# A change to a kernel

A Trainium2 kernel in Tile for eight cores. Each change is traced through the code before it is run; then its result is given, and at the end why.

## The inputs

From the reference program:

~~~python
kernel_name = 'mk_macaron_d1_jaxref_r8_fdc018'
_drawn_inputs = setup_float32
def setup_float32(seed: int=0):
    np.random.seed(seed)
    _w = jnp.asarray
    def _L0_attn_setup():
        import jax, jax.numpy as jnp
        import numpy as np
        D_MODEL = 256
        N_HEADS = 16
        HEAD_DIM = D_MODEL // N_HEADS
        key = jax.random.key(0)
        ks = jax.random.split(key, 5)
        b, l, d = (2, 256, D_MODEL)
        x = jax.random.normal(ks[0], (b, l, d), dtype=jnp.float32)
        s_qkv = 1.0 / np.sqrt(d)
        W_qkv = jax.random.uniform(ks[1], (3 * d, d), dtype=jnp.float32, minval=-s_qkv, maxval=s_qkv)
        b_qkv = jax.random.uniform(ks[2], (3 * d,), dtype=jnp.float32, minval=-s_qkv, maxval=s_qkv)
        W_out = jax.random.uniform(ks[3], (d, d), dtype=jnp.float32, minval=-s_qkv, maxval=s_qkv)
        b_out = jax.random.uniform(ks[4], (d,), dtype=jnp.float32, minval=-s_qkv, maxval=s_qkv)
        return {'x': x, 'W_qkv': W_qkv, 'b_qkv': b_qkv, 'W_out': W_out, 'b_out': b_out}
    _L0_attn_in = _L0_attn_setup()
    def _L0_ffn_setup():
        import jax, jax.numpy as jnp
        import numpy as np
        HIDDEN = 256
        N_EXPERTS = 8
        N_SHARED = 2
        TOP_K = 2
        MOE_FF = 176
        SHARED_FF = N_SHARED * MOE_FF
        SCALE = 2.5
        BATCH, SEQ = (2, 128)
        key = jax.random.key(0)
        ks = jax.random.split(key, 8)
        s = 0.02
        return {'hidden_states': jax.random.normal(ks[0], (BATCH, SEQ, HIDDEN), jnp.float32), 'gate_w': jax.random.normal(ks[1], (N_EXPERTS, HIDDEN), jnp.float32) * s, 'shared_wg': jax.random.normal(ks[2], (SHARED_FF, HIDDEN), jnp.float32) * s, 'shared_wu': jax.random.normal(ks[3], (SHARED_FF, HIDDEN), jnp.float32) * s, 'shared_wd': jax.random.normal(ks[4], (HIDDEN, SHARED_FF), jnp.float32) * s, 'exp_wg': jax.random.normal(ks[5], (N_EXPERTS, MOE_FF, HIDDEN), jnp.float32) * s, 'exp_wu': jax.random.normal(ks[6], (N_EXPERTS, MOE_FF, HIDDEN), jnp.float32) * s, 'exp_wd': jax.random.normal(ks[7], (N_EXPERTS, HIDDEN, MOE_FF), jnp.float32) * s}
    _L0_ffn_in = _L0_ffn_setup()
    _d = {'L0_attn_x': _L0_attn_in['x'], 'L0_attn_W_qkv': _L0_attn_in['W_qkv'], 'L0_attn_b_qkv': _L0_attn_in['b_qkv'], 'L0_attn_W_out': _L0_attn_in['W_out'], 'L0_attn_b_out': _L0_attn_in['b_out'], 'L0_ffn_gate_w': _L0_ffn_in['gate_w'], 'L0_ffn_shared_wg': _L0_ffn_in['shared_wg'], 'L0_ffn_shared_wu': _L0_ffn_in['shared_wu'], 'L0_ffn_shared_wd': _L0_ffn_in['shared_wd'], 'L0_ffn_exp_wg': _L0_ffn_in['exp_wg'], 'L0_ffn_exp_wu': _L0_ffn_in['exp_wu'], 'L0_ffn_exp_wd': _L0_ffn_in['exp_wd']}
    _x0 = _d['L0_attn_x']
    _d['L0_attn_x'] = jax.random.normal(jax.random.fold_in(jax.random.key(0), 1), (4, 1024, 256), dtype=_x0.dtype)
    del _x0
    return _d
def setup_float32(seed=0):
    import zlib
    import numpy as np
    out = dict(_drawn_inputs(seed))
    spreads = {}
    factors = {'L0_ffn_shared_wg': 2.873,
     'L0_ffn_shared_wu': 2.839,
     'L0_ffn_shared_wd': 2.84,
     'L0_ffn_gate_w': 3.099,
     'L0_ffn_exp_wg': 2.689}
    for name, (base, spread) in spreads.items():
        noise = np.random.default_rng([zlib.crc32(name.encode()), seed]).standard_normal(out[name].shape)
        drawn = base * np.exp(spread * noise) if base else spread * noise
        out[name] = jnp.asarray(drawn.astype(out[name].dtype))
    for name, factor in factors.items():
        out[name] = (out[name] * factor).astype(out[name].dtype)
    return out
def setup_inputs():
    return {k: jnp.asarray(v).astype(jnp.bfloat16) for k, v in setup_float32(0).items()}
~~~

## The kernel

This version passes the check below.

~~~python
import contextlib
import numpy as np
import ml_dtypes
from concourse import bass, mybir
from concourse.libnrt import (
    TRN2_NUM_CORES_PER_NODE,
    PhysicalAddress,
    get_dma_mask_from_physical,
    logical_to_physical_core_id,
)
NODE = TRN2_NUM_CORES_PER_NODE
F32 = mybir.dt.float32
BF16 = mybir.dt.bfloat16
ACT = mybir.ActivationFunctionType
ALU = mybir.AluOpType
POOL = mybir.EngineType.Pool
D = 256
T = 512
TT = 4
NE = 8
EF = 176
SF = 352
FE = NE * EF
FF = FE + SF
NF = 14
NH = 16
HD = 16
VA = HD + 1
EPS = 1e-5
KW = 2 * 4 * 128
VW = 4 * NH * VA
def input_shard_spec():
    return {"L0_attn_x": (("core_a", "core_b"), None, None)}
def _phys(arm, r):
    return logical_to_physical_core_id(arm.logical - arm.logical % 8 + r, arm.node_id_4, trn_type="TRN2")
def _send(cc, arm, dst_rank, dst, src, sem):
    d = _phys(arm, dst_rank)
    pa = PhysicalAddress.from_phys(d)
    mask = get_dma_mask_from_physical(_phys(arm, arm.logical % 8), d)
    cc.remote_dma(dst, src, remote_sem=sem, pid=pa.pnc, routing_id=pa.rid, dma_engine_mask=mask)
    return bin(mask).count("1")
def _total_at_0(arm):
    return sum(bin(get_dma_mask_from_physical(_phys(arm, r), _phys(arm, 0))).count("1") for r in range(8))
def kernel(tc, ins, outs):
    nc = tc.nc
    x_d = ins["L0_attn_x"]
    out_d = outs[0]
    ar = np.arange(128)
    big = np.float32(3e38)
    k32 = ar[:, None] % 32
    q32 = np.arange(32)[None, :]
    m_le = np.where(k32 <= q32, big, 0.0)
    m_lt = np.where(k32 < q32, big, 0.0)
    sel_np = np.zeros((128, 128), np.float32)
    for e in range(NE):
        sel_np[e, e * 16:(e + 1) * 16] = 1.0
    ca_np = np.concatenate([np.eye(128), m_le, sel_np], axis=1).astype(ml_dtypes.bfloat16)
    mk_np = np.stack([m_lt, m_le]).astype(ml_dtypes.bfloat16)
    cf_np = np.zeros((128, 10), np.float32)
    for h in range(4):
        cf_np[(ar % 64) // 16 == h, h] = 1.0
        cf_np[ar // 32 == h, 4 + h] = 1.0
    cf_np[:64, 8] = 0.25
    cf_np[64:, 9] = 0.25
    kk = (np.arange(4)[:, None, None] * 32 + np.zeros((1, 4, 1)) + np.arange(32)[None, None, :]).reshape(1, 512)
    md_np = np.full((2, 7, 128, 512), -1e30, np.float32)
    md_np[:, 0:3] = big
    md_np[0, 3] = np.where(kk < ar[:, None], big, -1e30)
    md_np[1, 3] = np.where(kk <= ar[:, None], big, -1e30)
    md_d = nc.inline_tensor(np.ascontiguousarray(md_np.astype(ml_dtypes.bfloat16)), name="md_const")
    ca_d = nc.inline_tensor(np.ascontiguousarray(ca_np), name="ca_const")
    mk_d = nc.inline_tensor(np.ascontiguousarray(mk_np), name="mk_const")
    cf_d = nc.inline_tensor(cf_np, name="cf_const")
    with (
        tc.sbuf_pool(name="const", bufs=1) as cp,
        tc.sbuf_pool(name="work", bufs=2) as wp,
        tc.psum_pool(name="ps", bufs=2) as pp,
        tc.manual_schedule(engines={POOL, mybir.EngineType.SP}),
        tc.tile_pool(name="dram", bufs=1, space=bass.MemoryType.DRAM) as dp,
    ):
        gates = {}
        last_act = [None]
        safe_path = [False]
        def after_gate(name):
            if safe_path[0]:
                return contextlib.nullcontext()
            return tc.issue_after(gates[name].ins) if name in gates else contextlib.nullcontext()
        def switch_table(name, table):
            with tc.issue_after(last_act[0].ins):
                gates[name] = nc.scalar.preload_act_table_set(table)
        def act_exp(out, in_):
            with after_gate("exp"):
                last_act[0] = nc.scalar.activation(out=out, in_=in_, func=ACT.Exp)
        def ps_g():
            return pp.tile([128, 2, 256], F32, name="pg", tag="pg", bufs=2, offset=0)
        def ps_u():
            return pp.tile([128, 2, 256], F32, name="pu", tag="pu", bufs=3, offset=4096)
        def ps_po():
            return pp.tile([128, 2, D], F32, name="po", tag="po", bufs=1, offset=10240)
        def ps_s():
            return pp.tile([128, 1024], F32, name="sp", tag="sp", bufs=2, offset=0)
        def ps_o():
            return pp.tile([128, NH, VA], F32, name="og", tag="og", bufs=2, offset=8192)
        def ps_m(shape, dt=F32):
            return pp.tile(shape, dt, name="pm", tag="pm", bufs=2, offset=12288)
        pid = nc.sync.partition_id()
        par = pid % 2
        nc.scalar.preload_act_table_set("silu_and_others")
        x0 = cp.tile([128, TT, D], BF16, name="x0")
        xv = x_d[0].rearrange("(t p two) d -> two p t d", two=2, p=128)
        nc.sync.dma_start(out=x0[:], in_=xv[bass.ds(par, 1)].rearrange("o p t d -> (o p) t d"))
        ca = cp.tile([128, 288], BF16, name="ca")
        nc.scalar.dma_start(out=ca[:], in_=ca_d[:, :])
        ident = ca[:, 0:128]
        mown = ca[:, 128:160]
        sell = ca[:, 160:288]
        gw = cp.tile([16, D], BF16, name="gw")
        nc.vector.memset(gw[:], 0.0)
        nc.scalar.dma_start(out=gw[0:NE, :], in_=ins["L0_ffn_gate_w"][:, :])
        cf = cp.tile([128, 10], F32, name="cf")
        nc.scalar.dma_start(out=cf[:], in_=cf_d[:, :])
        mask4, maskv, halfm = cf[:, 0:4], cf[:, 4:8], cf[:, 8:10]
        bcol = cp.tile([128, 6], BF16, name="bcol")
        nc.scalar.dma_start(out=bcol[:], in_=ins["L0_attn_b_qkv"][:].rearrange("(j p) -> p j", p=128))
        bo = cp.tile([128, D], BF16, name="bo")
        nc.scalar.dma_start(out=bo[:], in_=ins["L0_attn_b_out"][:].partition_broadcast(128))
        wdn = cp.tile([128, 2, FE], BF16, name="wdn", tag="wdn")
        wdp = cp.tile([128, 2, NF * 128], BF16, name="wdp", tag="wdp")
        wgT = cp.tile([128, 2, NF * 128], BF16, name="wgT")
        wuT = cp.tile([128, 2, NF * 128], BF16, name="wuT")
        for w in (wdp, wgT, wuT):
            nc.vector.memset(w[:, :, FF:NF * 128], 0.0)
        gwT = cp.tile([128, 2, 16], BF16, name="gwT")
        nc.sync.dma_start_transpose(out=wgT[:, :, FE:FF], in_=ins["L0_ffn_shared_wg"][:, :])
        nc.sync.dma_start_transpose(out=gwT[:], in_=gw[:])
        nc.sync.dma_start_transpose(out=wuT[:, :, FE:FF], in_=ins["L0_ffn_shared_wu"][:, :])
        eg = ins["L0_ffn_exp_wg"].rearrange("e f d -> (e f) d")
        eu = ins["L0_ffn_exp_wu"].rearrange("e f d -> (e f) d")
        for a, b in ((0, 3 * EF), (3 * EF, FE)):
            nc.sync.dma_start_transpose(out=wgT[:, :, a:b], in_=eg[a:b, :])
            nc.sync.dma_start_transpose(out=wuT[:, :, a:b], in_=eu[a:b, :])
        for dt in range(2):
            nc.sync.dma_start(
                out=wdn[:, dt, :].rearrange("p (e f) -> p e f", e=NE),
                in_=ins["L0_ffn_exp_wd"][:, dt * 128:(dt + 1) * 128, :].rearrange("e p f -> p e f"),
            )
        nc.sync.dma_start(
            out=wdp[:, :, FE:FF], in_=ins["L0_ffn_shared_wd"].rearrange("(j p) f -> p j f", p=128)
        )
        wqT = cp.tile([128, 2, 768], BF16, name="wqT")
        nc.sync.dma_start_transpose(out=wqT[:], in_=ins["L0_attn_W_qkv"][:, :])
        wdT = cp.tile([128, NF, D], BF16, name="wdT")
        wgL = cp.tile([128, 2, 3, 128], BF16, name="wgL")
        wuL = cp.tile([128, 2, 3, 128], BF16, name="wuL")
        for dt in range(2):
            v = wdn[:, dt, :].rearrange("p (e f) -> p e f", e=NE)
            nc.vector.tensor_copy(
                out=wdp[:, dt, 0:1024].rearrange("p (e c) -> p e c", e=NE), in_=v[:, :, 0:128]
            )
            nc.vector.tensor_copy(
                out=wdp[:, dt, 1024:FE].rearrange("p (j e c) -> p e j c", j=3, e=NE),
                in_=v[:, :, 128:EF].rearrange("p e (j c) -> p e j c", j=3),
            )
        for dt in range(2):
            nc.sync.dma_start_transpose(out=wdT[:, :, dt * 128:(dt + 1) * 128], in_=wdp[:, dt, :])
        woT = cp.tile([128, 2, D], BF16, name="woT")
        nc.sync.dma_start_transpose(out=woT[:], in_=ins["L0_attn_W_out"][:, :])
        mpar = cp.tile([128, 32], BF16, name="mpar")
        nc.sync.dma_start(out=mpar[:], in_=mk_d[bass.ds(par, 1)].rearrange("o p t -> (o p) t"))
        mhalf = cp.tile([128, 2], F32, name="mhalf")
        nc.gpsimd.memset(mhalf[:], -0.5)
        euler = cp.tile([128, TT, 2], F32, name="euler")
        nc.gpsimd.memset(euler[:], float(np.e))
        m8r = cp.tile([128, TT, 8], F32, name="m8r")
        wpad = cp.tile([128, TT, 128], BF16, name="wpad")
        nc.gpsimd.memset(wpad[:], 0.0)
        nc.gpsimd.memset(m8r[:], 3.0e38)
        kv = [cp.tile([128, KW + VW], BF16, name=f"kv{t}") for t in range(TT)]
        kvp = [cp.tile([128, KW + VW], BF16, name=f"kvp{t}") for t in range(TT)]
        pd = [cp.tile([128, 4, 4, 128], BF16, name=f"pd{i}") for i in range(2)]
        def kbd(b):
            return b[:, 0:KW].rearrange("p (j k h c) -> p j k h c", j=2, k=4, h=4)
        def vbd(b):
            return b[:, KW:KW + VW].rearrange("p (k h e) -> p k h e", k=16, h=4)
        def ln_stats(xt, t):
            st = wp.tile([128, 6], F32, name="st")
            mv = wp.tile([128, 2], F32, name="mv", bufs=4)
            rs = wp.tile([128, 1], F32, name="rs", bufs=4)
            nc.vector.bn_stats(out=st[:], in_=xt[:, t, :])
            nc.vector.bn_aggr(out=mv[:], in_=st[:])
            nc.vector.tensor_scalar(out=rs[:], in0=mv[:, 1:2], scalar1=EPS, scalar2=None, op0=ALU.add)
            nc.gpsimd.tensor_tensor(out=rs[:], in0=rs[:], in1=mhalf[:, 0:1], op=ALU.pow)
            return mv, rs
        def layernorm_tile(xt, t, dst, stats, copy=None):
            mv, rs = stats
            xn = wp.tile([128, D], BF16, name="xn")
            nc.vector.tensor_scalar(
                out=xn[:], in0=xt[:, t, :], scalar1=mv[:, 0:1], scalar2=rs[:], op0=ALU.subtract, op1=ALU.mult
            )
            tp = ps_m([128, 2, 128], BF16)
            for k in range(2):
                nc.tensor.transpose(tp[:, k, :], xn[:, k * 128:(k + 1) * 128], ident)
            if copy == "act":
                nc.scalar.activation(out=dst, in_=tp[:], func=ACT.Copy)
            else:
                nc.vector.tensor_copy(out=dst, in_=tp[:])
        def router_a(xT, ts, lp=None):
            n = len(ts)
            lg = ps_m([128, n, 16])
            for i, t in enumerate(ts):
                for k in range(2):
                    nc.tensor.matmul(
                        lg[:, i, :], lhsT=xT[:, k, t * 128:(t + 1) * 128], rhs=gwT[:, k, :],
                        start=(k == 0), stop=(k == 1),
                    )
            lgs = wp.tile([128, n, NE], F32, name="lgs")
            m8 = wp.tile([128, n, 8], F32, name="m8")
            sg = wp.tile([128, n, 2], F32, name="sg")
            rep = wp.tile([128, n, NE], F32, name="rep")
            isel = wp.tile([128, n, NE], F32, name="isel")
            is1 = wp.tile([128, n, NE], F32, name="is1")
            nc.vector.tensor_copy(out=lgs[:], in_=lg[:, :, 0:NE])
            for i in range(n):
                nc.vector.max(out=m8[:, i, :], in_=lgs[:, i, :])
            ng = wp.tile([128, n, 2], F32, name="ng")
            nc.vector.tensor_scalar(out=ng[:], in0=m8[:, :, 0:2], scalar1=-1.0, scalar2=None, op0=ALU.mult)
            nc.gpsimd.tensor_tensor(out=sg[:], in0=euler[:, 0:n, :], in1=ng[:], op=ALU.pow)
            nc.vector.tensor_copy(out=m8r[:, ts[0]:ts[0] + n, 0:2], in_=m8[:, :, 0:2])
            for i, t in enumerate(ts):
                nc.vector.match_replace(
                    out=rep[:, i, :], in_to_replace=m8r[:, t, :], in_values=lgs[:, i, :], imm_value=-3.0e38
                )
            nc.vector.tensor_tensor(out=isel[:], in0=lgs[:], in1=rep[:], op=ALU.not_equal)
            nc.vector.tensor_tensor(
                out=is1[:], in0=lgs[:], in1=m8[:, :, 0:1].broadcast_to([128, n, NE]), op=ALU.is_equal
            )
            return sg, isel, is1
        def router_b(ts, r):
            n = len(ts)
            sg, isel, is1 = r
            nc.vector.tensor_scalar(out=sg[:], in0=sg[:], scalar1=1.0, scalar2=None, op0=ALU.add)
            nc.vector.reciprocal(out=sg[:], in_=sg[:])
            sm = wp.tile([128, n, 1], F32, name="sm")
            nc.vector.scalar_tensor_tensor(
                out=sm[:], in0=sg[:, :, 0:1], scalar=1e-20, in1=sg[:, :, 1:2], op0=ALU.add, op1=ALU.add
            )
            nc.vector.reciprocal(out=sm[:], in_=sm[:])
            w2 = wp.tile([128, n, 2], F32, name="w2")
            nc.vector.scalar_tensor_tensor(
                out=w2[:], in0=sg[:], scalar=2.5, in1=sm[:].broadcast_to([128, n, 2]), op0=ALU.mult, op1=ALU.mult
            )
            dw = wp.tile([128, n, 1], F32, name="dw")
            nc.vector.tensor_tensor(out=dw[:], in0=w2[:, :, 0:1], in1=w2[:, :, 1:2], op=ALU.subtract)
            wv = wp.tile([128, n, NE], F32, name="wv")
            nc.vector.tensor_tensor(out=wv[:], in0=is1[:], in1=dw[:].broadcast_to([128, n, NE]), op=ALU.mult)
            nc.vector.tensor_tensor(
                out=wv[:], in0=wv[:], in1=w2[:, :, 1:2].broadcast_to([128, n, NE]), op=ALU.add
            )
            nc.vector.tensor_tensor(out=wpad[:, ts[0]:ts[0] + n, 0:NE], in0=wv[:], in1=isel[:], op=ALU.mult)
        def weights_bcast(ts, wball=None):
            n = len(ts) * 128
            tw = ps_m([128, n], BF16)
            for i, t in enumerate(ts):
                nc.tensor.transpose(tw[:, i * 128:(i + 1) * 128], wpad[:, t, :], ident)
            wT = wp.tile([128, n], BF16, name="wT")
            nc.vector.tensor_copy(out=wT[:], in_=tw[:])
            scr = dp.tile([NE, n], BF16, name="scr", tag=f"scr{n}", bufs=2)
            nc.sync.dma_start(out=scr[:], in_=wT[0:NE, :])
            if wball is None:
                wball = cp.tile([128, 9, n], BF16, name=f"wball{n}", tag=f"wball{n}", bufs=2 if n > 128 else 1)
            nc.sync.dma_start(
                out=wball[:, 0:8, :], in_=scr[:].rearrange("e t -> (e t)").partition_broadcast(128)
            )
            wl = ps_m([128, n])
            nc.tensor.matmul(wl[:], lhsT=sell, rhs=wT[:], start=True, stop=True)
            nc.vector.tensor_copy(out=wball[:, 8, :], in_=wl[:])
            return wball
        def weights_pe(ts, wball=None):
            n = len(ts) * 128
            wr = wp.tile([128, len(ts), NE, 16], BF16, name="wr")
            nc.vector.tensor_copy(
                out=wr[:], in_=wpad[:, ts[0]:ts[0] + len(ts), 0:NE].unsqueeze(3).broadcast_to(
                    [128, len(ts), NE, 16]
                )
            )
            if wball is None:
                wball = cp.tile([128, 9, n], BF16, name=f"wball{n}", tag=f"wball{n}", bufs=2 if n > 128 else 1)
            for e0 in range(0, 9, 2):
                es = list(range(e0, min(e0 + 2, 9)))
                wps = ps_m([128, 2, n])
                for j, e in enumerate(es):
                    for i, t in enumerate(ts):
                        lhsT = wpad[:, t, e:e + 1].broadcast_to([128, 128]) if e < 8 else wr[:, i].rearrange(
                            "p e c -> p (e c)"
                        )
                        nc.tensor.matmul(
                            wps[:, j, i * 128:(i + 1) * 128], lhsT=lhsT, rhs=ident, start=True, stop=True
                        )
                nc.scalar.activation(out=wball[:, e0:e0 + len(es), :], in_=wps[:, 0:len(es), :], func=ACT.Copy)
            return wball
        PAIRS = [(11, 12), (13, 0), (1, 2), (3, 4), (5, 6), (7, 8), (9, 10)]
        NP = len(PAIRS)
        def lhs_up(w, wl, k, f):
            if f < 8:
                return w[:, k, f * EF:f * EF + 128]
            if f < 11:
                return wl[:, k, f - 8, :]
            return w[:, k, FE + (f - 11) * 128:FE + (f - 10) * 128]
        def up(xT, hf, p, h):
            g, u = ps_g(), ps_u()
            for ps, w, wl in ((g, wgT, wgL), (u, wuT, wuL)):
                for i, f in enumerate(PAIRS[p]):
                    for k in range(2):
                        nc.tensor.matmul(
                            ps[:, i, :], lhsT=lhs_up(w, wl, k, f), rhs=xT[:, k, hf * 256:(hf + 1) * 256],
                            start=(k == 0), stop=(k == 1), skip_group_check=True,
                        )
            s = wp.tile([128, 2, 256], BF16, name="s", bufs=3)
            with after_gate("silu"):
                silu = nc.scalar.activation(out=s[:], in_=g[:], func=ACT.Silu)
            if not safe_path[0]:
                last_act[0] = silu
            nc.vector.tensor_tensor(out=h[:, 2 * p:2 * p + 2, :], in0=u[:], in1=s[:], op=ALU.mult)
        def gate(h, p, wball):
            if p == 0:
                return
            if p == 1:
                ho, wo = h[:, 3, :], wball[:, 0, :]
            elif p == 6:
                ho, wo = h[:, 12:14, :], wball[:, 8:9, :].broadcast_to([128, 2, 256])
            else:
                ho, wo = h[:, 2 * p:2 * p + 2, :], wball[:, 2 * p - 3:2 * p - 1, :]
            nc.vector.tensor_tensor(out=ho, in0=ho, in1=wo, op=ALU.mult)
        def down(h, p, po):
            for t in range(2):
                for i, f in enumerate(PAIRS[p]):
                    nc.tensor.matmul(
                        po[:, t, :], lhsT=h[:, 2 * p + i, t * 128:(t + 1) * 128], rhs=wdT[:, f, :],
                        start=(p == 0 and i == 0 and t == 0), stop=(p == NP - 1 and i == 1),
                        skip_group_check=True,
                    )
        def new_h():
            return cp.tile([128, NF, 256], BF16, name="h", tag="h", bufs=2)
        xnT = cp.tile([128, 2, T], BF16, name="xnT")
        sts = [ln_stats(x0, t) for t in range(TT)]
        for t in range(TT):
            layernorm_tile(x0, t, xnT[:, :, t * 128:(t + 1) * 128], sts[t], copy="act")
        x1 = cp.tile([128, TT, D], F32, name="x1")
        x1b = cp.tile([128, TT, D], F32, name="x1b")
        x2 = cp.tile([128, TT, D], F32, name="x2")
        xaT = cp.tile([128, 2, T], BF16, name="xaT")
        xcT = cp.tile([128, 2, T], BF16, name="xcT")
        qpad = cp.tile([128, 2, 2, T], BF16, name="qpad")
        cvec = cp.tile([128, D], F32, name="cvec")
        bq = cp.tile([128, 6], F32, name="bq")
        bqh = cp.tile([128, 2, 2], F32, name="bqh")
        hA, hB = new_h(), new_h()
        ALLT = list(range(TT))
        rt = router_a(xnT, ALLT)
        up(xnT, 0, 0, hA)
        router_b(ALLT, rt)
        wb1all = cp.tile([128, 9, T], BF16, name="wb1all", tag="wball")
        wbA, wbB = wb1all[:, :, 0:256], wb1all[:, :, 256:512]
        weights_pe([0, 1], wbA)
        weights_bcast([2, 3], wbB)
        up(xnT, 0, 1, hA)
        for w, wl in ((wgT, wgL), (wuT, wuL)):
            for k in range(2):
                nc.vector.tensor_copy(
                    out=wl[:, k].rearrange("p j (e c) -> p e j c", e=NE),
                    in_=w[:, k, 0:FE].rearrange("p (e f) -> p e f", e=NE)[:, :, 128:EF].rearrange(
                        "p e (j c) -> p e j c", j=3
                    ),
                )
        up(xnT, 0, 2, hA)
        up(xnT, 0, 3, hA)
        for i in range(2):
            for j in range(1, 4):
                nc.gpsimd.memset(pd[i][:, j, :, 0:32 * j], 0.0)
        for t in range(TT):
            nc.vector.tensor_copy(
                out=vbd(kv[t])[:, :, :, HD:VA],
                in_=maskv.unsqueeze(1).unsqueeze(3).broadcast_to([128, 16, 4, 1]),
            )
        nc.vector.tensor_copy(out=bq[:], in_=bcol[:])
        for j in range(2):
            nc.vector.tensor_scalar(
                out=bqh[:, j, :], in0=halfm, scalar1=bq[:, j:j + 1], scalar2=None, op0=ALU.mult
            )
        cctx = tc.collective(
            replica_groups=[list(range(8))], shared_outs=[b[:] for b in kvp], sems=TT, alternate_barrier_sems=True
        )
        cc = cctx.__enter__()
        for p in range(4, NP):
            up(xnT, 0, p, hA)
        def prep_steps(t, po):
            ts = slice(t * 128, (t + 1) * 128)
            early = t < 2
            st = {}
            def s0():
                nc.vector.scalar_tensor_tensor(
                    out=x1[:, t, :], in0=po[:, t % 2, :], scalar=0.5, in1=x0[:, t, :], op0=ALU.mult, op1=ALU.add
                )
                st["s"] = ln_stats(x1, t)
            def s1():
                layernorm_tile(x1, t, xaT[:, :, ts], st["s"], copy="act" if early else None)
                st["xrep"] = xrep = wp.tile([128, 2, 4, 4, 32], BF16, name="xrep")
                for k in range(2):
                    nc.gpsimd.tensor_copy(
                        out=xrep[:, k],
                        in_=xaT[:, k, ts].rearrange("p (b c) -> p b c", b=4).unsqueeze(2).broadcast_to(
                            [128, 4, 4, 32]
                        ),
                    )
            def s2():
                qk = ps_m([128, 4, 128])
                for jj in (2, 3, 0, 1):
                    for k in range(2):
                        nc.tensor.matmul(
                            qk[:, jj, :], lhsT=wqT[:, k, jj * 128:(jj + 1) * 128], rhs=xaT[:, k, ts],
                            start=(k == 0), stop=(k == 1),
                        )
                ksb = wp.tile([128, 2, 128], BF16, name="ksb")
                for j in range(2):
                    nc.scalar.activation(
                        out=ksb[:, j, :], in_=qk[:, 2 + j, :], func=ACT.Identity, bias=bq[:, 2 + j:3 + j]
                    )
                for hh in range(4):
                    nc.vector.tensor_scalar(
                        out=kbd(kv[t])[:, :, :, hh, :], in0=ksb[:].rearrange("p j (k c) -> p j k c", k=4),
                        scalar1=mask4[:, hh:hh + 1], scalar2=None, op0=ALU.mult,
                    )
                for j in range(2):
                    for hf in range(2):
                        if early:
                            nc.scalar.activation(
                                out=qpad[:, j, hf, ts], in_=qk[:, j, :], func=ACT.Identity,
                                bias=bqh[:, j, hf:hf + 1], scale=halfm[:, hf:hf + 1],
                            )
                        else:
                            nc.vector.tensor_scalar(
                                out=qpad[:, j, hf, ts], in0=qk[:, j, :], scalar1=bq[:, j:j + 1],
                                scalar2=halfm[:, hf:hf + 1], op0=ALU.add, op1=ALU.mult,
                            )
            def sv(half):
                vps = ps_m([128, 2 * D])
                for i in range(2):
                    kb = 2 * half + i
                    for k in range(2):
                        nc.tensor.matmul(
                            vps[:, i * D:(i + 1) * D],
                            lhsT=st["xrep"][:, k, kb].rearrange("p h c -> p (h c)"),
                            rhs=wqT[:, k, 2 * D:3 * D], start=(k == 0), stop=(k == 1),
                        )
                vd = vbd(kv[t])[:, 8 * half:8 * half + 8, :, 0:HD]
                vs = vps[:].rearrange("p (k h e) -> p k h e", k=8, h=4)
                if early and half == 0:
                    for hh in range(4):
                        nc.scalar.activation(
                            out=vd[:, :, hh, :], in_=vs[:, :, hh, :], func=ACT.Copy, scale=maskv[:, hh:hh + 1]
                        )
                else:
                    nc.vector.tensor_tensor(
                        out=vd, in0=vs, in1=maskv.unsqueeze(1).unsqueeze(3).broadcast_to([128, 8, 4, HD]),
                        op=ALU.mult,
                    )
            def s3():
                sv(0)
            def s4():
                sv(1)
                n = 0
                for arm in tc.SwitchCoreId([POOL], n=4 * NODE):
                    n = _send(cc, arm, (arm.logical % 8) ^ 1, kvp[t][:], kv[t][:], cc.sems[t])
                cc.wait_inc(cc.sems[t], n, acquire=[kvp[t][:]])
            return [s0, s1, s2, s3, s4]
        def cvec_step():
            cvp = ps_m([128, D])
            for j in range(2):
                nc.tensor.matmul(
                    cvp[:], lhsT=bcol[:, 4 + j:5 + j].broadcast_to([128, 128]), rhs=woT[:, j, :],
                    start=(j == 0), stop=(j == 1),
                )
            nc.vector.tensor_tensor(out=cvec[:], in0=cvp[:], in1=bo[:], op=ALU.add)
        def x1b_step(t):
            nc.vector.tensor_tensor(out=x1b[:, t, :], in0=x1[:, t, :], in1=cvec[:], op=ALU.add)
        poA = ps_po()
        up(xnT, 1, 0, hB)
        for p in range(3):
            gate(hA, p, wbA)
        up(xnT, 1, 1, hB)
        down(hA, 0, poA)
        down(hA, 1, poA)
        gate(hA, 3, wbA)
        gate(hA, 4, wbA)
        up(xnT, 1, 2, hB)
        down(hA, 2, poA)
        down(hA, 3, poA)
        gate(hA, 5, wbA)
        gate(hA, 6, wbA)
        up(xnT, 1, 3, hB)
        down(hA, 4, poA)
        down(hA, 5, poA)
        down(hA, 6, poA)
        p0, p1 = prep_steps(0, poA), prep_steps(1, poA)
        p0[0]()
        p1[0]()
        poB = ps_po()
        gate(hB, 1, wbB)
        gate(hB, 2, wbB)
        up(xnT, 1, 4, hB)
        p0[1]()
        p1[1]()
        gate(hB, 3, wbB)
        up(xnT, 1, 5, hB)
        down(hB, 0, poB)
        p0[2]()
        gate(hB, 4, wbB)
        up(xnT, 1, 6, hB)
        switch_table("exp", "exp_and_others")
        p1[2]()
        gate(hB, 5, wbB)
        p0[3]()
        down(hB, 1, poB)
        p0[4]()
        gate(hB, 6, wbB)
        cvec_step()
        og = {}
        og_first = {}
        def smm(sp, c, w, src, g, kb, q0):
            nc.tensor.matmul(
                sp[:, c:c + w],
                lhsT=(kv if src == 0 else kvp)[kb // 4][:, 0:KW].rearrange("p (j k c) -> p j k c", j=2, k=4)[
                    :, g // 2, kb % 4, :
                ],
                rhs=qpad[:, g // 2, g % 2, q0:q0 + w], start=True, stop=True, skip_group_check=True,
            )
        def pv(lhsT, src, g, kb, qt):
            if qt not in og:
                og[qt] = ps_o()
                og_first[qt] = True
            nc.tensor.matmul(
                og[qt][:, g * 4:(g + 1) * 4, :], lhsT=lhsT,
                rhs=vbd((kv if src == 0 else kvp)[kb // 4])[:, (kb % 4) * 4 + g, :, :],
                start=og_first[qt], stop=False, skip_group_check=True,
            )
            og_first[qt] = False
        def units_of(src, qt, pdt):
            q0 = qt * 128
            msk = mown if src == 0 else mpar[:]
            fulls = [(g, kb) for kb in range(4 * qt) for g in range(4)]
            def mask(j):
                dv = pdt[:, j, :, j * 32:(j + 1) * 32]
                nc.vector.tensor_tensor(
                    out=dv, in0=dv, in1=msk.unsqueeze(1).broadcast_to([128, 4, 32]), op=ALU.min
                )
            def diag(js, rest):
                sp = {}
                widths = [128 - 32 * j for j in js]
                offs = [0, 512] if js[0] == 0 else [0, 256]
                def S():
                    sp[0] = t = ps_s()
                    for j, w, o in zip(js, widths, offs):
                        for g in range(4):
                            smm(t, o + g * w, w, src, g, 4 * qt + j, q0 + 32 * j)
                    for i, (g, kb) in enumerate(rest):
                        smm(t, 512 + i * 128, 128, src, g, kb, q0)
                def E():
                    t = sp[0]
                    for j, w, o in zip(js, widths, offs):
                        act_exp(pdt[:, j, :, 32 * j:128], t[:, o:o + 4 * w].rearrange("p (g c) -> p g c", g=4))
                        mask(j)
                    if rest:
                        sp[1] = pt = wp.tile([128, 1024], BF16, name="pt", bufs=4)
                        n = len(rest) * 128
                        act_exp(pt[:, 0:n], t[:, 512:512 + n])
                def V():
                    for i, (g, kb) in enumerate(rest):
                        pv(sp[1][:, i * 128:(i + 1) * 128], src, g, kb, qt)
                    for j in js:
                        for g in range(4):
                            pv(pdt[:, j, g, :], src, g, 4 * qt + j, qt)
                return S, E, V
            def full(blocks):
                sp = {}
                def S():
                    sp[0] = t = ps_s()
                    for i, (g, kb) in enumerate(blocks):
                        smm(t, i * 128, 128, src, g, kb, q0)
                def E():
                    sp[1] = pt = wp.tile([128, 1024], BF16, name="pt", bufs=4)
                    n = len(blocks) * 128
                    act_exp(pt[:, 0:n], sp[0][:, 0:n])
                def V():
                    for i, (g, kb) in enumerate(blocks):
                        pv(sp[1][:, i * 128:(i + 1) * 128], src, g, kb, qt)
                return S, E, V
            us = [diag((0, 1), []), diag((2, 3), fulls[:4])]
            todo = fulls[4:]
            while todo:
                us.append(full(todo[:8]))
                todo = todo[8:]
            return us
        mv3 = {}
        rls = cp.tile([128, TT, NH, 1], F32, name="rls")
        ones = cp.tile([128, 1], BF16, name="ones")
        nc.gpsimd.memset(ones[:], 1.0)
        nbad = cp.tile([1, 1], mybir.dt.int32, name="nbad")
        def count_bad():
            rlf = rls[:].rearrange("p t h o -> p (t h o)")
            rc = wp.tile([128, TT * NH], F32, name="rc")
            bad = wp.tile([128, TT * NH], BF16, name="bad")
            nc.vector.tensor_scalar(out=rc[:], in0=rlf, scalar1=1e-30, scalar2=1e18, op0=ALU.max, op1=ALU.min)
            nc.vector.tensor_tensor(out=bad[:], in0=rlf, in1=rc[:], op=ALU.not_equal)
            cnt = ps_m([1, TT * NH])
            nc.tensor.matmul(
                cnt[:], lhsT=ones[:], rhs=bad[:], start=True, stop=True
            )
            nc.vector.tensor_reduce(out=nbad[:], in_=cnt[:], axis=mybir.AxisListType.X, op=ALU.max)
        def true_max_path(po, wb):
            AX = mybir.AxisListType
            safe_path[0] = True
            kvd = dp.tile([2 * TT, 128, KW + VW], BF16, name="kvd")
            for n in range(2 * TT):
                nc.sync.dma_start(out=kvd[n], in_=(kv if n < TT else kvp)[n % TT][:])
            md = cp.tile([128, 2 * TT, 512], BF16, name="md", tag="wdp")
            mx = cp.tile([128, NH], F32, name="mx")
            oacc = cp.tile([128, NH, VA], F32, name="oacc")
            kst = cp.tile([128, KW + VW], BF16, name="kst", tag="wdn")
            zero = cp.tile([128, 256], BF16, name="zero")
            xq = cp.tile([128, 1, D], F32, name="xq")
            xqT = cp.tile([128, 2, 128], BF16, name="xqT")
            nc.vector.memset(zero[:], 0.0)
            def scores(g, n, qt):
                sp = ps_u()
                spf = sp[:].rearrange("p a b -> p (a b)")
                nc.tensor.matmul(
                    spf, lhsT=qpad[:].rearrange("p j f t -> p (j f t)")[:, bass.ds(g * 512 + qt * 128, 128)],
                    rhs=kst[:, bass.ds((g // 2) * 512, 512)], start=True, stop=True,
                )
                sc = wp.tile([128, 4, 4, 32], F32, name="sc", bufs=1)
                nc.vector.tensor_tensor(
                    out=sc[:].rearrange("p k h c -> p (k h c)"), in0=spf,
                    in1=md[:, bass.ds(n, 1), :].rearrange("p o c -> p (o c)"), op=ALU.min,
                )
                return sc
            with tc.For_i(0, TT, 1) as qt:
                nc.sync.dma_start(
                    out=md[:, 0:TT, :], in_=md_d[1, bass.ds(3 - qt, TT)].rearrange("t p c -> p t c")
                )
                nc.sync.dma_start(
                    out=md[:, TT:2 * TT, :],
                    in_=md_d[bass.ds(par, 1), bass.ds(3 - qt, TT)].rearrange("o t p c -> p (o t) c"),
                )
                nc.vector.memset(mx[:], -3e38)
                nc.vector.memset(oacc[:], 0.0)
                with tc.For_i(0, 2 * TT, 1) as n:
                    nc.sync.dma_start(out=kst[:], in_=kvd[bass.ds(n, 1)].rearrange("o p c -> (o p) c"))
                    mn = wp.tile([128, NH], F32, name="mn")
                    for g in range(4):
                        sc = scores(g, n, qt)
                        nc.vector.tensor_reduce(
                            out=mn[:, 4 * g:4 * g + 4].unsqueeze(2), in_=sc[:].rearrange("p k h c -> p h k c"),
                            axis=AX.XY, op=ALU.max,
                        )
                    nc.vector.tensor_tensor(out=mx[:], in0=mx[:], in1=mn[:], op=ALU.max)
                with tc.For_i(0, 2 * TT, 1) as n:
                    nc.sync.dma_start(out=kst[:], in_=kvd[bass.ds(n, 1)].rearrange("o p c -> (o p) c"))
                    with tc.For_i(0, 4, 1) as g:
                        sc = scores(g, n, qt)
                        pe = wp.tile([128, 4, 128], BF16, name="pe", bufs=1)
                        nc.vector.tensor_tensor(
                            out=sc[:], in0=sc[:],
                            in1=mx[:, bass.ds(g * 4, 4)].unsqueeze(1).unsqueeze(3).broadcast_to([128, 4, 4, 32]),
                            op=ALU.subtract,
                        )
                        nc.scalar.activation(
                            out=pe[:].rearrange("p k c -> p (k c)"), in_=sc[:].rearrange("p k h c -> p (k h c)"),
                            func=ACT.Exp,
                        )
                        tp = pp.tile([128, 4, 128], BF16, name="pg", tag="pg", bufs=2, offset=0)
                        for kb in range(4):
                            nc.tensor.transpose(tp[:, kb, :], pe[:, kb, :], ident)
                        pt = wp.tile([128, 1024], BF16, name="pt", bufs=4)
                        nc.vector.tensor_copy(out=pt[:, 0:512], in_=tp[:].rearrange("p k q -> p (k q)"))
                        o = ps_m([128, 4, VA])
                        vv = kst[:, KW:KW + VW].rearrange("p (k g) -> p k g", k=4)
                        for kb in range(4):
                            nc.tensor.matmul(
                                o[:].rearrange("p h e -> p (h e)"), lhsT=pt[:, kb * 128:(kb + 1) * 128], rhs=vv[:, kb, bass.ds(g * 4 * VA, 4 * VA)],
                                start=(kb == 0), stop=(kb == 3),
                            )
                        oa = oacc[:, bass.ds(g * 4, 4), :]
                        nc.vector.tensor_tensor(out=oa, in0=oa, in1=o[:], op=ALU.add)
                rl = wp.tile([128, NH, 1], F32, name="rl")
                nc.vector.reciprocal(out=rl[:], in_=oacc[:, :, HD:VA])
                on = wp.tile([128, NH, HD], BF16, name="on")
                nc.vector.tensor_tensor(
                    out=on[:], in0=oacc[:, :, 0:HD], in1=rl[:].broadcast_to([128, NH, HD]), op=ALU.mult
                )
                onf = on[:].rearrange("p h e -> p (h e)")
                tp = ps_m([128, 2, 128], BF16)
                for k in range(2):
                    nc.tensor.transpose(tp[:, k, :], onf[:, k * 128:(k + 1) * 128], ident)
                onT = wp.tile([128, 2, 128], BF16, name="onT")
                nc.vector.tensor_copy(out=onT[:], in_=tp[:])
                pa = ps_m([128, D])
                for k in range(2):
                    nc.tensor.matmul(pa[:], lhsT=onT[:, k, :], rhs=woT[:, k, :], start=(k == 0), stop=(k == 1))
                nc.vector.tensor_tensor(
                    out=xq[:, 0, :], in0=pa[:], in1=x1b[:, bass.ds(qt, 1), :].rearrange("p o d -> p (o d)"),
                    op=ALU.add,
                )
                nc.vector.tensor_copy(out=x2[:, bass.ds(qt, 1), :], in_=xq[:])
                layernorm_tile(xq, 0, xqT[:], ln_stats(xq, 0))
                nc.vector.tensor_copy(out=xcT[:, :, bass.ds(qt * 128, 128)], in_=xqT[:])
                router_b([0], router_a(xqT, [0]))
                wq = weights_bcast([0])
                nc.vector.tensor_copy(out=wb[:, :, bass.ds(qt * 128, 128)], in_=wq[:])
            for t in range(2):
                nc.tensor.matmul(
                    po[:, t, :], lhsT=zero[:, 0:128], rhs=zero[:], start=(t == 0), stop=False, skip_group_check=True
                )
            def ffn_tile(lg, lu, f, we):
                g, u = ps_g(), ps_u()
                for ps, lw in ((g, lg), (u, lu)):
                    for k in range(2):
                        nc.tensor.matmul(
                            ps[:, 0, :], lhsT=lw(k), rhs=xcT[:, k, 0:256], start=(k == 0), stop=(k == 1)
                        )
                sl = wp.tile([128, 256], BF16, name="sl")
                ht = wp.tile([128, 256], BF16, name="ht")
                nc.scalar.activation(out=sl[:], in_=g[:, 0, :], func=ACT.Silu)
                nc.vector.tensor_tensor(out=ht[:], in0=u[:, 0, :], in1=sl[:], op=ALU.mult)
                if we is not None:
                    nc.vector.tensor_tensor(
                        out=ht[:], in0=ht[:], in1=wb[:, we, 0:256].rearrange("p o c -> p (o c)"), op=ALU.mult
                    )
                for t in range(2):
                    nc.tensor.matmul(
                        po[:, t, :], lhsT=ht[:, t * 128:(t + 1) * 128],
                        rhs=wdT[:, bass.ds(f, 1), :].rearrange("p o d -> p (o d)"),
                        start=False, stop=False, skip_group_check=True,
                    )
            with tc.For_i(0, NE, 1) as f:
                ffn_tile(
                    lambda k: wgT[:, k, bass.ds(f * EF, 128)], lambda k: wuT[:, k, bass.ds(f * EF, 128)],
                    f, bass.ds(f, 1),
                )
            with tc.For_i(0, 3, 1) as f:
                ffn_tile(
                    lambda k: wgL[:, k, bass.ds(f, 1), :].rearrange("p o c -> p (o c)"),
                    lambda k: wuL[:, k, bass.ds(f, 1), :].rearrange("p o c -> p (o c)"),
                    f + 8, slice(8, 9),
                )
            with tc.For_i(0, 3, 1) as f:
                ffn_tile(
                    lambda k: wgT[:, k, bass.ds(f * 128 + FE, 128)], lambda k: wuT[:, k, bass.ds(f * 128 + FE, 128)],
                    f + 11, None,
                )
            safe_path[0] = False
        def finish_steps(qt):
            st = {}
            def f0():
                o = og[qt]
                rl = wp.tile([128, NH, 1], F32, name="rl") if safe_path[0] else rls[:, qt]
                nc.vector.reciprocal(out=rl[:], in_=o[:, :, HD:VA])
                st["on"] = on = wp.tile([128, NH, HD], BF16, name="on")
                nc.vector.tensor_tensor(
                    out=on[:], in0=o[:, :, 0:HD], in1=rl[:].broadcast_to([128, NH, HD]), op=ALU.mult
                )
            def f1():
                onf = st["on"][:].rearrange("p h e -> p (h e)")
                tp = ps_m([128, 2, 128], BF16)
                for k in range(2):
                    nc.tensor.transpose(tp[:, k, :], onf[:, k * 128:(k + 1) * 128], ident)
                st["onT"] = onT = wp.tile([128, 2, 128], BF16, name="onT")
                nc.vector.tensor_copy(out=onT[:], in_=tp[:])
            def f2():
                pa = ps_m([128, D])
                for k in range(2):
                    nc.tensor.matmul(
                        pa[:], lhsT=st["onT"][:, k, :], rhs=woT[:, k, :], start=(k == 0), stop=(k == 1)
                    )
                nc.vector.tensor_tensor(out=x2[:, qt, :], in0=pa[:], in1=x1b[:, qt, :], op=ALU.add)
                mv3[qt] = ln_stats(x2, qt)
            def f3():
                layernorm_tile(x2, qt, xcT[:, :, qt * 128:(qt + 1) * 128], mv3[qt])
            return [f0, f1, f2, f3]
        phases = [(0, 0), (0, 1), (1, 0), (1, 1), (0, 2), (0, 3), (1, 2), (1, 3)]
        units, last = [], {}
        for n, (src, qt) in enumerate(phases):
            units += units_of(src, qt, pd[n % 2])
            last[(src, qt)] = len(units) - 1
        NU = len(units)
        p2, p3 = prep_steps(2, poB), prep_steps(3, poB)
        fill = {i: [] for i in range(NU + 8)}
        def add(i, *fs):
            fill[i].extend(fs)
        add(0, lambda: down(hB, 2, poB), p1[3])
        add(1, lambda: down(hB, 3, poB), p1[4])
        add(2, lambda: down(hB, 4, poB), lambda: down(hB, 5, poB), lambda: down(hB, 6, poB), p2[0], p3[0])
        add(3, lambda: x1b_step(0))
        add(4, p2[1], p3[1], lambda: x1b_step(1))
        add(5, p2[2])
        add(6, p2[3], p3[2])
        add(7, p2[4])
        add(8, p3[3])
        add(9, p3[4])
        add(10, lambda: x1b_step(2))
        add(11, lambda: x1b_step(3))
        for qt in range(3):
            base = last[(1, qt)] + 1
            for k, f in enumerate(finish_steps(qt)):
                add(base + k, f)
        rts = {}
        wb2all = cp.tile([128, 9, T], BF16, name="wb2all", tag="wball")
        wb2 = [wb2all[:, :, 0:256], wb2all[:, :, 256:512]]
        add(last[(1, 1)] + 5, lambda: rts.__setitem__(0, router_a(xcT, [0, 1])))
        add(last[(1, 1)] + 6, lambda: router_b([0, 1], rts[0]))
        add(last[(1, 1)] + 9, lambda: weights_bcast([0, 1], wb2[0]))
        def run(i):
            for f in fill.get(i, ()):
                f()
        units[0][0]()
        units[1][0]()
        units[0][1]()
        for i in range(NU + 1):
            if i + 2 < NU:
                units[i + 2][0]()
            if i + 1 < NU:
                units[i + 1][1]()
            if 0 <= i - 1:
                units[i - 1][2]()
            run(i)
        assert not any(fill[i] for i in range(NU + 1, NU + 8))
        y = [cp.tile([128, D], BF16, name=f"y{t}") for t in range(TT)]
        gath = [cp.tile([128, 8, D], BF16, name=f"gath{t}") for t in range(TT)]
        ov = out_d.rearrange("b (t p two) d -> t p b (two d)", two=2, p=128)
        switch_table("silu", "silu_and_others")
        f3 = finish_steps(3)
        h2A, h2B = new_h(), new_h()
        for f in f3:
            f()
        rt = router_a(xcT, [2, 3])
        router_b([2, 3], rt)
        poA = ps_po()
        up(xcT, 0, 0, h2A)
        up(xcT, 0, 1, h2A)
        gate(h2A, 1, wb2[0])
        up(xcT, 0, 2, h2A)
        gate(h2A, 2, wb2[0])
        down(h2A, 0, poA)
        weights_pe([2, 3], wb2[1])
        count_bad()
        up(xcT, 0, 3, h2A)
        gate(h2A, 3, wb2[0])
        down(h2A, 1, poA)
        up(xcT, 0, 4, h2A)
        cctx.__exit__(None, None, None)
        with tc.collective(
            replica_groups=[list(range(8))], shared_outs=[g[:] for g in gath], sems=TT, alternate_barrier_sems=True
        ) as cc:
            def emit(t, po):
                nc.vector.scalar_tensor_tensor(
                    out=y[t][:], in0=po[:, t % 2, :], scalar=0.5, in1=x2[:, t, :], op0=ALU.mult, op1=ALU.add
                )
                for arm in tc.SwitchCoreId([POOL], n=4 * NODE):
                    r = arm.logical % 8
                    _send(cc, arm, 0, gath[t][:, r, :], y[t][:], cc.sems[t])
            gate(h2A, 4, wb2[0])
            down(h2A, 2, poA)
            up(xcT, 0, 5, h2A)
            gate(h2A, 5, wb2[0])
            down(h2A, 3, poA)
            up(xcT, 0, 6, h2A)
            gate(h2A, 6, wb2[0])
            down(h2A, 4, poA)
            up(xcT, 1, 0, h2B)
            down(h2A, 5, poA)
            up(xcT, 1, 1, h2B)
            down(h2A, 6, poA)
            count = nc.values_load(nbad[:], min_val=0, max_val=128)
            with tc.If(count > 0):
                true_max_path(poA, wb2all)
            emit(0, poA)
            emit(1, poA)
            up(xcT, 1, 2, h2B)
            poB = ps_po()
            gate(h2B, 1, wb2[1])
            gate(h2B, 2, wb2[1])
            up(xcT, 1, 3, h2B)
            gate(h2B, 3, wb2[1])
            down(h2B, 0, poB)
            down(h2B, 1, poB)
            up(xcT, 1, 4, h2B)
            gate(h2B, 4, wb2[1])
            down(h2B, 2, poB)
            up(xcT, 1, 5, h2B)
            gate(h2B, 5, wb2[1])
            down(h2B, 3, poB)
            up(xcT, 1, 6, h2B)
            gate(h2B, 6, wb2[1])
            down(h2B, 4, poB)
            down(h2B, 5, poB)
            down(h2B, 6, poB)
            emit(2, poB)
            emit(3, poB)
            for arm in tc.SwitchCoreId([POOL], n=4 * NODE):
                if arm.logical % 8 == 0:
                    for t in range(TT):
                        cc.wait_inc(cc.sems[t], _total_at_0(arm), acquire=[gath[t][:]])
        for t in range(TT):
            nc.sync.dma_start(
                out=ov[t], in_=gath[t][:].rearrange("p (b two) d -> p b (two d)", two=2), cond=(pid == 0)
            )
~~~

## The check

Each version is built for the chip and then run in the instruction-level simulator with its race detector on. The run must end, and the outputs must be finite and agree with the reference within bounds. A version can fail by a data race, a semaphore race, a deadlock, NaN or inf, wrong values, a read of memory that it has not written, or a refusal by the build. The simulator fills memory that was never written with NaN and refuses most reads of bytes that still belong to an earlier tile. Tile gives a tile its slot at its first write; tiles of one tag take their slots in the order in which the code first writes them, while other ready work may be reordered; a deadlock over slots is found when the kernel is built.

## Change 1, to the kernel above

~~~diff
--- before.py
+++ after.py
@@ -811,7 +811,7 @@
         for qt in range(3):
             base = last[(1, qt)] + 1
             for k, f in enumerate(finish_steps(qt)):
-                add(base + k, f)
+                add(base + (0, 2, 3, 5)[k], f)
         rts = {}
         wb2all = cp.tile([128, 9, T], BF16, name="wb2all", tag="wball")
         wb2 = [wb2all[:, :, 0:256], wb2all[:, :, 256:512]]
~~~

### Trace

1. There is one hunk, in the loop `for qt in range(3)`. `add(base + k, f)` becomes `add(base + (0, 2, 3, 5)[k], f)`. Three of the four closures of `finish_steps(qt)` move to other `fill` slots: f1 and f2 one later, f3 two later. Touched through them are work tags `on`, `onT`, `xn`, `mv`, `rs`, PSUM tag `pm`, and tiles `x2` and `xcT`. No shape, semaphore or tile size changes.

2. Unit counts. `units_of` gives two diag units, plus ceil((16·qt − 4)/8) full units when qt > 0. That is 2, 4, 6 and 8 units for qt = 0, 1, 2, 3. The phases occupy (0,0): 0–1; (0,1): 2–5; (1,0): 6–7; (1,1): 8–11; (0,2): 12–17; (0,3): 18–25; (1,2): 26–31; (1,3): 32–39. NU is 40, and `last` for (1,0), (1,1), (1,2) is 7, 11, 31.

3. New slots. For qt = 0, base is 8: f0 8, f1 10, f2 11, f3 13. For qt = 1, base is 12: f0 12, f1 14, f2 15, f3 17. For qt = 2, base is 32: f0 32, f1 34, f2 35, f3 37. Before the change, f3 sat at 11, 15 and 35.

4. Do any steps drop out of the loop? `fill` has keys 0..47 and `range(NU + 1)` runs 0..40. The largest new index is 37, so every closure runs and the `assert not any(...)` holds.

5. Do the rotating tiles survive the longer gaps? `on` has 2 slots: qt = 0 writes it at 8 and reads it at 10, qt = 1 at 12 and 14, qt = 2 at 32 and 34. No second `on` falls inside a gap. `mv` and `rs` have 4 slots: qt = 0 fills them in f2 at 11 and uses them in f3 at 13, and no `ln_stats` is called between, since the prep calls to s0 are at index 2. For qt = 1 the span is 15 to 17, likewise clear.

6. Is the `og` slot freed late? `og` has 2 buffers, and its reader is f0, whose offset stays 0. `pv` of qt = 2 first runs at i = 13 (unit 12), after f0 of qt = 0 at 8. That closes the accumulator question.

7. Is `x1b` ready for f2? `x1b_step(0)` is at 3 and `x1b_step(1)` at 4, before f2 at 11 and 15. `x1b_step(2)` at 10 is before 35.

8. Who reads `xcT`? In the `fill` schedule the line is `add(last[(1, 1)] + 5, lambda: rts.__setitem__(0, router_a(xcT, [0, 1])))`; `router_b` follows it at +6. With `last[(1, 1)]` = 11, `router_a` is called at i = 16, `router_b` at 17 and `weights_bcast` at 20. These offsets were not moved.

9. Who writes those bytes? f3 is the writer in this stretch: `layernorm_tile(x2, qt, xcT[:, :, qt * 128:(qt + 1) * 128], mv3[qt])`. Columns 0:128 are written at 13, before 16. Columns 128:256 are written at 17, one trip after the reader at 16.

10. Does any ordering repair this? `run(i)` calls the `fill` entries in index order, so the transpose copy into `xcT[:, :, 128:256]` appears in code after the matmuls with `lhsT=xT[:, k, t * 128:(t + 1) * 128]`, t = 1. Dependencies come from the recorded access history, so the later write is a write after a read: it waits for those matmuls. The wait keeps the wrong order and also excludes a data race.

11. What do the bytes hold? `xcT = cp.tile([128, 2, T], BF16, name="xcT")` has its own name and tag in a one-buffer pool. No memset covers it, and the other writer, inside `true_max_path`, comes later still. Columns 128:256 of both k planes have never been written at the read, so the simulator presents NaN there. The first offending instruction is the router matmul for i = 1, k = 0 into `lg[:, 1, :]`. From there NaN would go to `lgs`, `m8` and `wpad`.

12. Remaining readers: f3 of qt = 2 at 37 and `finish_steps(3)` after the loop precede `router_a(xcT, [2, 3])`. The `up(xcT, 0, ...)` calls also come after the loop. These are sound.

13. Weighing: step 9 is certain on every schedule, because the code order itself places the read first. The first event is a read of unwritten SBUF in `router_a`. NaN further along is its consequence, so a NaN report is the second candidate. Forecast: failure by reading memory never written.

Verdict before the run: it reads memory that it has not written, or goes out of bounds (chance of passing: 3 in 100).

### Result

The version read memory that it had not written, or went out of bounds.

~~~text
concourse.bass_interp.WorkerFailure: Worker process crashed during simulation: 1 (exit code 1), 2 (exit code 1), 3 (exit code 1), 4 (exit code 1), 5 (exit code 1), 6 (exit code 1), 7 (exit code 1), 8 (exit code 1)
Worker 1 raised RuntimeError: Attempt to read data for sbuf tensor xcT_231 (id: 58) accessed memory that's uninitialized
(The other workers' errors are in this exception's `raised`, and on stderr.)
~~~

## Trying a fix

Steps 8 to 11 found this fault: the tensor in the message, `xcT_231`, is the tile `xcT`, which `router_a(xcT, [0, 1])` reads at index 16 before f3 of qt = 1 writes columns 128:256 at 17. The router calls must follow index 17.

~~~diff
--- before.py
+++ after.py
@@ -816,6 +816,6 @@
         wb2all = cp.tile([128, 9, T], BF16, name="wb2all", tag="wball")
         wb2 = [wb2all[:, :, 0:256], wb2all[:, :, 256:512]]
-        add(last[(1, 1)] + 5, lambda: rts.__setitem__(0, router_a(xcT, [0, 1])))
-        add(last[(1, 1)] + 6, lambda: router_b([0, 1], rts[0]))
+        add(last[(1, 1)] + 7, lambda: rts.update({0: router_a(xcT, [0, 1])}))
+        add(last[(1, 1)] + 8, lambda: router_b([0, 1], rts[0]))
         add(last[(1, 1)] + 9, lambda: weights_bcast([0, 1], wb2[0]))
         def run(i):
~~~

`router_a` runs at index 18, after f3 at 17, and `router_b` at 19, still before `weights_bcast` at 20. `rts.update` stores the same entry, and the spread of the finish steps stays. No tile, buffer or count is added, and all indices stay below 41. The remaining risk is a slot-order conflict in tag `pm`, but each of its tiles is written and read within one step, so a pass is expected. Chance of passing: 95 in 100.

The patched version passed the check.

The run confirms that `router_a` at 18 and `router_b` at 19 give an accepted order; the patched version was not run on a chip. This cures the fault and keeps the whole spread `(0, 2, 3, 5)`. It gives up some distance: `weights_bcast` stays at 20, so it now comes one index after `router_b` instead of three. The two moved lines were not tested separately, and no other line needs mending.

## Why change 1 failed

The deciding rule is that the bytes a matmul reads from a tile must be written before it in code order, because the derived dependencies keep the order in which the code stands. It comes from the code and from the check's refusal of unwritten memory. Before the change, f3 of qt = 1 stood at 15, one index ahead of `router_a`.

On a chip (not run) the router would take tokens 128:256 from stale bytes, giving wrong expert weights in `wb2[0]`.

The trace in hindsight. Steps 8 and 9 decided it. The recounts agree: NU 40, `last` values 7, 11 and 31, new slots 8, 10, 11, 13, then 12, 14, 15, 17, then 32, 34, 35, 37. Step 10's point, that ordering preserves the wrong order, holds. One consequence in step 11 was not reached: "From there NaN would go to `lgs`, `m8` and `wpad`"; the run stopped at the read itself. The result settles the choice left in step 13 between an unwritten read and NaN. Step 11's exact instruction, i = 1 and k = 0, follows from the code order but is not named by the message. The patched version passed with only the two router calls moved, as that order asks.

To carry over. When closures in a hand-indexed fill schedule are delayed, compute the new index of each writer and compare it with the fixed index of every consumer of that tile, such as `router_a` on `xcT`, because derived dependencies preserve a read placed before its write.
